# A change to a kernel

A Trainium2 kernel in raw Bass. Each change is traced through the code before it is run; then its result is given, and at the end why.

## The inputs

The reference program's inputs, by name, type and shape:

~~~text
x: float32 [1250, 512]
src: int32 [21250]
dst: int32 [21250]
L0_gnn_eps: float32 []
L0_gnn_W1: float32 [512, 1024]
L0_gnn_b1: float32 [1024]
L0_gnn_g1: float32 [1024]
L0_gnn_be1: float32 [1024]
L0_gnn_W2: float32 [1024, 512]
L0_gnn_b2: float32 [512]
L0_gnn_g2: float32 [512]
L0_gnn_be2: float32 [512]
L1_gnn_W1: float32 [512, 256]
L1_gnn_b1: float32 [256]
L1_gnn_W2: float32 [256, 512]
L1_gnn_b2: float32 [512]
~~~

## The kernel

This version passes the check below. Parts that the changes do not touch are left out, as marked.

~~~python
from contextlib import ExitStack
import concourse.bass as bass
from concourse import mybir
from concourse.alu_op_type import AluOpType as ALU
F32 = mybir.dt.float32
F32R = mybir.dt.float32r
BF16 = mybir.dt.bfloat16
I32 = mybir.dt.int32
ACT = mybir.ActivationFunctionType
AX_X = mybir.AxisListType.X
P = 128
EPS = 1e-5
BANK = 512
def cdiv(a, b):
    return -(-a // b)
def gnn_kernel(nc, x, src, dst, eps, w1, b1, g1, be1, w2, b2, g2, be2, lw1, lb1, lw2, lb2, out, at_spill):
    N, D = x.shape
    (E,) = src.shape
    H = w1.shape[1]
    L = lw1.shape[1]
    NT = cdiv(N, P)
    rows = [min(P, N - P * k) for k in range(NT)]
    DT, HT, LT = D // P, H // P, L // P
    WIN = 10
    NW = N // WIN
    RUN = 2 * P
    WG = 5
    NG = NW // WG
    KEYS = NT * WIN
    GCOLS = WG * KEYS
    ER = NW
    EC = E // ER
    assert N % WIN == 0 and NW % WG == 0 and E % ER == 0 and GCOLS <= BANK and NW <= P
    CH = [(0, 250), (250, 750), (750, 1250)]
    CHG = [5, 15, 25]
    assert CH[-1][1] == N and all(g * WG * WIN == c[1] for g, c in zip(CHG, CH))
    BT = HT + DT
    BIG = 4096.0
    ctx = ExitStack()
    with ctx:
        def sem(name):
            return ctx.enter_context(nc.semaphore(name))
        base = cdiv(nc.sbuf_base, 64) * 64
        KB = 1024
        R_X, R_X2, R_AT = base, base + 20 * KB, base + 60 * KB
        R_H0 = R_AT + cdiv(NT * N * 4, 64) * 64
        R_W = R_H0 + 2 * DT * N * 4
        R_HOT = R_W + 32 * KB
        R_MISC = R_HOT + 2 * cdiv(N * 4, 64) * 64
        cursor = [R_MISC]
        def at(name, shape, dt, offset):
            return nc.alloc_sbuf_tensor_at(name, shape, dt, offset=offset)
        def misc(name, shape, dt):
            n = 4 if dt != BF16 else 2
            for s in shape[1:]:
                n *= s
            o = cursor[0]
            cursor[0] += cdiv(n, 32) * 32
            return at(name, shape, dt, o)
# ... lines 60 to 64 left out
        AT = at("AT", [P, NT, N], F32R, R_AT)
# ... lines 66 to 78 left out
        lw2l = at("lw2l", [P, LT, D], F32R, R_H0 + DT * N * 4 + 12 * KB)
        lw1h = at("lw1h", [P, DT, L], F32R, R_HOT)
        lw1l = at("lw1l", [P, DT, L], F32R, R_HOT + 4 * KB)
        ATr = [at("ATr0", [P, 8, N], F32, R_X2), at("ATr1", [P, NT - 8, N], F32, R_W + 20 * KB)]
        A = at("A", [P, NT, N], F32R, R_AT)
        uh = at("uh", [P, NT, L], F32R, R_W)
        ul = at("ul", [P, NT, L], F32R, R_W + 10 * KB)
        vh = at("vh", [P, LT, N], F32R, R_H0)
# ... lines 87 to 92 left out
        TMP = [R_W]
        def tmp(name, shape, dt):
            o = TMP[0]
            TMP[0] += cdiv(shape[1] * 4, 32) * 32
            return at(name, shape, dt, o)
# ... lines 98 to 103 left out
        after = tmp("after", [P, NW], F32)
# ... lines 105 to 112 left out
        over = tmp("over", [P, RUN], F32)
# ... lines 114 to 122 left out
        ident = misc("ident", [P, P], F32)
# ... lines 124 to 138 left out
        lb1h = misc("lb1h", [1, L], F32R)
        lb1l = misc("lb1l", [1, L], F32R)
        b2_all = misc("b2_all", [P, D], F32)
        deg = misc("deg", [P, NT], F32)
        deg1 = misc("deg1", [P, NT], F32)
        stats = misc("stats", [P, 18], F32)
        mv = misc("mv", [P, 2], F32)
# ... lines 146 to 152 left out
        u32 = misc("u32", [P, 2, L], F32)
        xth = at("xth", [P, 2, D], F32R, R_H0 + DT * N * 4)
        xtl = at("xtl", [P, 2, D], F32R, R_H0 + DT * N * 4 + 4 * KB)
        assert cursor[0] <= nc.sbuf_usable_end, (cursor[0], nc.sbuf_usable_end)
        ps = ctx.enter_context(nc.psum_tensor("ps", [P, 8, BANK], F32))
        dst_in, prev_in, src_in, eps_in_s, par_in, lb1_in, b2_in = (
            sem(n) for n in ("dst_in", "prev_in", "src_in", "eps_in_s", "par_in", "lb1_in", "b2_in"))
        x_in, w1_in, w2_in, lw_in, x_again = (sem(n) for n in ("x_in", "w1_in", "w2_in", "lw_in", "x_again"))
        spilled, AT_in, stored = sem("spilled"), sem("AT_in"), sem("stored")
        prev_set, const, ident_set = sem("prev_set"), sem("const"), sem("ident_set")
        dve = sem("dve")
        pool = sem("pool")
# ... lines 165 to 169 left out
        hot, built, AT_set = sem("hot"), sem("built"), sem("AT_set")
        gen_hot, gen_used, gen_sum, gen_copied = (
            sem(n) for n in ("gen_hot", "gen_used", "gen_sum", "gen_copied"))
        h0_sum, h0h_set, h0l_set = sem("h0_sum"), sem("h0h_set"), sem("h0l_set")
        z_sum, var_set, std_set, aff_set, act_set = (
            sem(n) for n in ("z_sum", "var_set", "std_set", "aff_set", "act_set"))
        a1h_set, a1l_set, a1l_last, w2h_set, w2l_set, deg_set = (
            sem(n) for n in ("a1h_set", "a1l_set", "a1l_last", "w2h_set", "w2l_set", "deg_set"))
        lwh_set, lwl_set = sem("lwh_set"), sem("lwl_set")
        h2_T, ln_var, ln_std_s, ln_aff, x1_set, x1_T, xth_set, xtl_set = (
            sem(n) for n in ("h2_T", "ln_var", "ln_std_s", "ln_aff", "x1_set", "x1_T", "xth_set", "xtl_set"))
        u_sum, u32_set, uh_set, ul_set, loops_set, A_T, A_set = (
            sem(n) for n in ("u_sum", "u32_set", "uh_set", "ul_set", "loops_set", "A_T", "A_set"))
        v_sum, vh_set, vl_set, base_set = sem("v_sum"), sem("vh_set"), sem("vl_set"), sem("base_set")
        y_sum, r2_set, ln2_var, ln2_std, ln2_aff, out_set = (
            sem(n) for n in ("y_sum", "r2_set", "ln2_var", "ln2_std", "ln2_aff", "out_set"))
        full = P * (N // P)
        def zbank(t, n):
            return 2 + 3 * (t % 2) + n
        def a1(part, kt):
            return part[kt // (HT // 2)][:, kt % (HT // 2), :]
        def atr(k):
            return ATr[0][:, k, :] if k < 8 else ATr[1][:, k - 8, :]
        NI = len(CH) * DT
        units = [(c * DT + d, k) for c in range(len(CH)) for d in range(DT) for k in range(NT)]
        per = DT * NT
# ... lines 196 to 204 left out
        def _(sp):
            sp.dma_start(dst_i[0:ER, :], dst.rearrange("(p f) -> p f", p=ER)).then_inc(dst_in, 16)
            sp.wait_ge(prev_set, 1)
            with nc.allow_non_contiguous_dma("one column of the edge rows"):
                sp.dma_start(prev_i[1:ER, :], dst.rearrange("(p f) -> p f", p=ER)[0:ER - 1, EC - 1:EC]
                             ).then_inc(prev_in, 16)
            half = NT // 2
            sp.dma_start(xs[:, 0:half, :], x[0:half * P, :].rearrange("(t p) d -> p t d", p=P)).then_inc(x_in, 16)
            sp.dma_start(xs[:, half:NT - 1, :], x[half * P:full, :].rearrange("(t p) d -> p t d", p=P)
                         ).then_inc(x_in, 16)
            sp.dma_start(xs[0:rows[-1], NT - 1, :], x[full:N, :]).then_inc(x_in, 16)
            sp.dma_start(src_i[0:ER, :], src.rearrange("(p f) -> p f", p=ER)).then_inc(src_in, 16)
            sp.dma_start(b2_all[:, :], lb2.rearrange("(o d) -> o d", o=1).broadcast_to([P, D])).then_inc(b2_in, 16)
            sp.dma_start(lb1r[:, :], lb1.rearrange("(o d) -> o d", o=1)).then_inc(lb1_in, 16)
            sp.wait_ge(xh_set, NT)
            sp.wait_ge(xl_set, NT)
            sp.dma_start(w1s[:, :, :], w1.rearrange("(k p) n -> p k n", p=P)).then_inc(w1_in, 16)
            sp.wait_ge(w1h_set, 1)
            sp.wait_ge(w1l_set, DT)
            sp.dma_start(w2s[:, :, :], w2.rearrange("(k p) n -> p k n", p=P)).then_inc(w2_in, 16)
            sp.wait_ge(AT_set, NG)
            sp.dma_start(at_spill, AT[:, :, :].bitcast(F32).rearrange("p k n -> p (k n)")).then_inc(spilled, 16)
            sp.wait_ge(z_sum, HT)
            sp.dma_start(lws[:, :, :], lw1.rearrange("(k p) n -> p k n", p=P)).then_inc(lw_in, 16)
            sp.dma_start(lw2s[:, :, :], lw2.rearrange("(k p) n -> p k n", p=P)).then_inc(lw_in, 16)
            sp.wait_ge(w2h_set, HT)
            sp.wait_ge(w2l_set, HT)
            sp.dma_start(xs[:, 0:NT - 1, :], x[0:full, :].rearrange("(t p) d -> p t d", p=P)).then_inc(x_again, 16)
            sp.dma_start(xs[0:rows[-1], NT - 1, :], x[full:N, :]).then_inc(x_again, 16)
            sp.wait_ge(z_sum, BT)
            sp.wait_ge(spilled, 16)
            sp.dma_start(ATr[0][:, :, :], at_spill[:, 0:8 * N].rearrange("p (k n) -> p k n", n=N)).then_inc(AT_in, 16)
            sp.dma_start(ATr[1][:, :, :], at_spill[:, 8 * N:NT * N].rearrange("p (k n) -> p k n", n=N)
                         ).then_inc(AT_in, 16)
            for k in range(NT):
                sp.wait_ge(out_set, k + 1)
                sp.dma_start(out[P * k:P * k + rows[k], :], xs[0:rows[k], k, :]).then_inc(stored, 16)
            sp.wait_ge(stored, 16 * NT)
            sp.wait_ge(src_in, 16)
        @block.gpsimd
        def _(pl):
            n = [0]
            def link(ins):
                n[0] += 1
                ins.then_inc(pool, 1)
                pl.wait_ge(pool, n[0])
# ... lines 251 to 270 left out
            nc.gpsimd.indirect_dma_start(run_s[0:NW, :], None, src.rearrange("(e o) -> e o", o=1),
                                         bass.IndirectOffsetOnAxis(ap=start_i[0:NW, :], axis=0)).then_inc(run_s_in, 16)
            for k in range(NT):
                pl.wait_ge(xh_set, k + 1)
                nc.gpsimd.tensor_tensor(xl[0:rows[k], k, :], xs[0:rows[k], k, :],
                                        xh[0:rows[k], k, :].bitcast(F32), ALU.subtract).then_inc(xl_set, 1)
            pl.wait_ge(w1h_set, 1)
            for d in range(DT):
                nc.gpsimd.tensor_tensor(wl[:, :, d * P:d * P + P], w1s[:, d, :].rearrange("p (m c) -> p m c", c=P),
                                        wh[:, :, d * P:d * P + P].bitcast(F32), ALU.subtract).then_inc(w1l_set, 1)
            for t in range(HT):
                pl.wait_ge(w2h_set, t + 1)
                nc.gpsimd.tensor_tensor(wl[:, t, :], w2s[:, t, :], wh[:, t, :].bitcast(F32),
                                        ALU.subtract).then_inc(w2l_set, 1)
                if t < HT - 1:
                    pl.wait_ge(a1h_set, t + 1)
                    nc.gpsimd.tensor_tensor(a1(a1l, t), a32[t % 2][:, :], a1(a1h, t).bitcast(F32),
                                            ALU.subtract).then_inc(a1l_set, 1)
            pl.wait_ge(lwh_set, 3)
            nc.gpsimd.tensor_tensor(lw1l[:, :, :], lws[:, :, :], lw1h[:, :, :].bitcast(F32),
                                    ALU.subtract).then_inc(lwl_set, 1)
            nc.gpsimd.tensor_tensor(lw2l[:, :, :], lw2s[:, :, :], lw2h[:, :, :].bitcast(F32),
                                    ALU.subtract).then_inc(lwl_set, 1)
            nc.gpsimd.tensor_tensor(lb1l[:, :], lb1r[:, :], lb1h[:, :].bitcast(F32),
                                    ALU.subtract).then_inc(lwl_set, 1)
            def loops(k):
                s = atr(k)[0:rows[k], P * k:P * k + rows[k]]
                nc.gpsimd.tensor_tensor(s, s, ident[0:rows[k], 0:rows[k]], ALU.add).then_inc(loops_set, 1)
            def u_low(k):
                pl.wait_ge(uh_set, k + 1)
                nc.gpsimd.tensor_tensor(ul[0:rows[k], k, :], u32[0:rows[k], k % 2, :],
                                        uh[0:rows[k], k, :].bitcast(F32), ALU.subtract).then_inc(ul_set, 1)
            for k in range(NT):
                u_low(k)
                if k == 3:
                    pl.wait_ge(AT_in, 32)
                    for j in range(NT):
                        loops(j)
        @block.scalar
        def _(act):
            for r, (v, t) in enumerate(((b1, HT), (g1, HT), (be1, HT), (b2, DT), (g2, DT), (be2, DT))):
                r0 = r * HT if r < 3 else 3 * HT + (r - 3) * DT
                act.dma_start(par_r[r0:r0 + t, :], v.rearrange("(t p) -> t p", p=P)).then_inc(par_in, 16)
            act.dma_start(eps_in[:, :], eps.rearrange("(o d) -> o d", o=1).broadcast_to([P, 1])).then_inc(eps_in_s, 16)
            for k in range(NT):
                if k == 0 or k == NT // 2 or k == NT - 1:
                    act.wait_ge(x_in, 48)
                nc.scalar.activation(xh[0:rows[k], k, :], xs[0:rows[k], k, :], ACT.Copy).then_inc(xh_set, 1)
            def group_out(g):
                act.wait_ge(built, g + 1)
                nc.scalar.activation(
                    AT[:, :, g * WG * WIN:(g + 1) * WG * WIN].rearrange("p k (w d) -> p k w d", w=WG),
                    ps[:, g % 2, 0:GCOLS].rearrange("p (w k d) -> p k w d", w=WG, k=NT), ACT.Copy
                ).then_inc(AT_set, 1)
            def h0_high(i):
                c, d = divmod(i, DT)
                c0, c1 = CH[c]
                act.wait_ge(h0_sum, i + 1)
                nc.scalar.activation(h0h[:, d, c0:c1], ps[:, 2 + i % 6, 0:c1 - c0], ACT.Copy).then_inc(h0h_set, 1)
# ... lines 330 to 351 left out
            def affine(t):
                act.wait_ge(var_set, t + 1)
                nc.scalar.activation(std[:, :], mv[:, 1:2], ACT.Sqrt, bias=epsc[:, :]).then_inc(std_set, 1)
                act.wait_ge(aff_set, t + 1)
                o = a32[t % 2][:, :] if t < HT else h2[:, t - HT, :]
                if t < HT and t >= 2:
                    act.wait_ge(a1l_set, t - 1)
                if t == HT:
                    act.wait_ge(z_sum, HT)
                z0 = zbank(t, 0)
                n0 = CH[0][1]
                nc.scalar.activation(o[:, 0:n0], ps[:, z0, 0:n0], ACT.Relu, bias=col[:, 3:4],
                                     scale=col[:, 2:3]).then_inc(act_set, 1)
                nc.scalar.activation(o[:, n0:N].rearrange("p (b c) -> p b c", b=2),
                                     ps[:, z0 + 1:z0 + 3, 0:(N - n0) // 2], ACT.Relu, bias=col[:, 3:4],
                                     scale=col[:, 2:3]).then_inc(act_set, 1)
            def w2_high(t):
                act.wait_ge(z_sum, t + 1)
                if t == 0:
                    act.wait_ge(w2_in, 16)
                nc.scalar.activation(wh[:, t, :], w2s[:, t, :], ACT.Copy).then_inc(w2h_set, 1)
            for t in range(HT):
                affine(t)
                if t == 0:
                    act.wait_ge(h0_sum, NI)
                if t == HT // 2:
                    act.wait_ge(spilled, 16)
                    act.wait_ge(deg_set, 1)
                act.wait_ge(act_set, 2 * t + 2)
                nc.scalar.activation(a1(a1h, t), a32[t % 2][:, :], ACT.Copy).then_inc(a1h_set, 1)
                w2_high(t)
            act.wait_ge(lw_in, 32)
            act.wait_ge(lb1_in, 16)
            act.wait_ge(a1l_set, HT - 1)
            act.wait_ge(a1l_last, 1)
            nc.scalar.activation(lw1h[:, :, :], lws[:, :, :], ACT.Copy).then_inc(lwh_set, 1)
            nc.scalar.activation(lw2h[:, :, :], lw2s[:, :, :], ACT.Copy).then_inc(lwh_set, 1)
            nc.scalar.activation(lb1h[:, :], lb1r[:, :], ACT.Copy).then_inc(lwh_set, 1)
            for t in range(HT, BT):
                affine(t)
            def ln_root(k):
                act.wait_ge(ln_var, k + 1)
                r = rows[k]
                nc.scalar.activation(ln_std[0:r, k % 2:k % 2 + 1], ln_mv[0:r, k % 2, 1:2], ACT.Sqrt,
                                     bias=epsc[0:r, :]).then_inc(ln_std_s, 1)
            def ln_apply(k):
                act.wait_ge(ln_aff, k + 1)
                r = rows[k]
                nc.scalar.activation(xs[0:r, k, :], xs[0:r, k, :], ACT.Identity, bias=ln_r[0:r, k % 2, 1:2],
                                     scale=ln_r[0:r, k % 2, 0:1]).then_inc(x1_set, 1)
            def xt_high(k):
                r = rows[k]
                act.wait_ge(x1_T, k + 1)
                if k == 0:
                    act.wait_ge(lwl_set, 3)
                if k >= 2:
                    act.wait_ge(u_sum, k - 1)
                nc.scalar.activation(xth[:, k % 2, :].rearrange("p (d c) -> p d c", c=P)[:, :, 0:r],
                                     ps[:, 2 + k % 2, :].rearrange("p (d c) -> p d c", c=P)[:, :, 0:r],
                                     ACT.Copy).then_inc(xth_set, 1)
            def u_relu(k):
                r = rows[k]
                act.wait_ge(u_sum, k + 1)
                if k >= 2:
                    act.wait_ge(ul_set, k - 1)
                nc.scalar.activation(u32[0:r, k % 2, :], ps[0:r, 4 + k % 2, 0:L], ACT.Relu).then_inc(u32_set, 1)
                act.wait_ge(u32_set, k + 1)
                nc.scalar.activation(uh[0:r, k, :], u32[0:r, k % 2, :], ACT.Copy).then_inc(uh_set, 1)
            def A_out(j):
                kd, q = divmod(j, 3)
                act.wait_ge(A_T, j + 1)
                c0, c1 = q * BANK, min(N, (q + 1) * BANK)
                nc.scalar.activation(A[0:rows[kd], kd, c0:c1], ps[0:rows[kd], 6 + j % 2, 0:c1 - c0],
                                     ACT.Copy).then_inc(A_set, 1)
            for s in range(NT + 3):
                if 0 <= s - 1 < NT:
                    ln_apply(s - 1)
# ... lines 429 to 431 left out
                    xt_high(s - 2)
                if 0 <= s - 3 < NT:
                    u_relu(s - 3)
                if s >= 7:
                    for j in range(5 * (s - 7), 5 * (s - 6)):
                        A_out(j)
            for i in range(LT * len(CH)):
                m, c = divmod(i, len(CH))
                c0, c1 = CH[c]
                act.wait_ge(v_sum, i + 1)
                nc.scalar.activation(vh[:, m, c0:c1], ps[:, i, 0:c1 - c0], ACT.Copy).then_inc(vh_set, 1)
            def ln2_root(k):
                act.wait_ge(ln2_var, k + 1)
                r = rows[k]
                nc.scalar.activation(ln_std[0:r, k % 2:k % 2 + 1], ln_mv[0:r, k % 2, 1:2], ACT.Sqrt,
                                     bias=epsc[0:r, :]).then_inc(ln2_std, 1)
            def ln2_apply(k):
                act.wait_ge(ln2_aff, k + 1)
                r = rows[k]
                nc.scalar.activation(xs[0:r, k, :], xs[0:r, k, :], ACT.Identity, bias=ln_r[0:r, k % 2, 1:2],
                                     scale=ln_r[0:r, k % 2, 0:1]).then_inc(out_set, 1)
# ... lines 453 to 458 left out
        def _(v):
            n = [0]
            def link(ins):
                n[0] += 1
                ins.then_inc(dve, 1)
                v.wait_ge(dve, n[0])
# ... lines 465 to 509 left out
            def one_hots(g):
                if g >= 2:
                    v.wait_ge(built, g - 1)
                w = slice(g * WG, (g + 1) * WG)
                nc.vector.tensor_tensor(
                    hot_s[g % 2][:, :, :, :], iota2[:, None, :, :].broadcast_to([P, WG, P, 2]),
                    loT[:, w, None, :].broadcast_to([P, WG, P, 2]), ALU.is_equal).then_inc(hot, 1)
                nc.vector.tensor_tensor(
                    hot_k[g % 2][:, :, :, :], iota2[:, None, 0:KEYS, :].broadcast_to([P, WG, KEYS, 2]),
                    keyT[:, w, None, :].broadcast_to([P, WG, KEYS, 2]), ALU.is_equal).then_inc(hot, 1)
            def h0_low(i):
                c, d = divmod(i, DT)
                c0, c1 = CH[c]
                v.wait_ge(h0h_set, i + 1)
                nc.vector.tensor_tensor(h0l[:, d, c0:c1], ps[:, 2 + i % 6, 0:c1 - c0],
                                        h0h[:, d, c0:c1].bitcast(F32), ALU.subtract).then_inc(h0l_set, 1)
# ... lines 526 to 560 left out
            def batch_norm(t):
                v.wait_ge(z_sum, t + 1)
                if t == 0:
                    v.wait_ge(par_set, 1)
                i = t if t < HT else t + 2 * HT
                step = HT if t < HT else DT
                b, g, be = (par[:, i + j * step:i + j * step + 1] for j in range(3))
                for c, (c0, c1) in enumerate(CH):
                    link(nc.vector.bn_stats(stats[:, 6 * c:6 * c + 6], ps[:, zbank(t, c), 0:c1 - c0]))
                nc.vector.bn_aggr(mv[:, :], stats[:, :]).then_inc(var_set, 1)
                v.wait_ge(var_set, t + 1)
                link(nc.vector.tensor_tensor(col[:, 0:1], mv[:, 0:1], b, ALU.add))
                link(nc.vector.tensor_tensor(col[:, 1:2], b, col[:, 0:1], ALU.subtract))
                v.wait_ge(std_set, t + 1)
                link(nc.vector.reciprocal(rstd[:, :], std[:, :]))
                if t >= 1:
                    v.wait_ge(act_set, 2 * t)
                link(nc.vector.tensor_tensor(col[:, 2:3], rstd[:, :], g, ALU.mult))
                nc.vector.scalar_tensor_tensor(out=col[:, 3:4], in0=col[:, 1:2], scalar=col[:, 2:3], in1=be,
                                               op0=ALU.mult, op1=ALU.add).then_inc(aff_set, 1)
            degs = [0, 3, 6, 8, 10]
            for t in range(HT):
                batch_norm(t)
                if t < len(degs) - 1:
                    a, b = degs[t], degs[t + 1]
                    link(nc.vector.tensor_reduce(deg[:, a:b], AT[:, a:b, :].bitcast(F32), AX_X, ALU.add))
                    if t == len(degs) - 2:
                        nc.vector.tensor_scalar(deg1[:, :], deg[:, :], 1.0, None, ALU.add).then_inc(deg_set, 1)
            v.wait_ge(a1h_set, HT)
            nc.vector.tensor_tensor(a1(a1l, HT - 1), a32[(HT - 1) % 2][:, :], a1(a1h, HT - 1).bitcast(F32),
                                    ALU.subtract).then_inc(a1l_last, 1)
            for t in range(HT, BT):
                batch_norm(t)
            def ln_stats(k):
                r = rows[k]
                v.wait_ge(h2_T, k + 1)
                link(nc.vector.scalar_tensor_tensor(out=xs[0:r, k, :], in0=xs[0:r, k, :], scalar=2.0,
                                                    in1=ps[0:r, k % 2, :], op0=ALU.mult, op1=ALU.add))
                link(nc.vector.bn_stats(ln_s[0:r, k % 2, :], xs[0:r, k, :]))
                nc.vector.bn_aggr(ln_mv[0:r, k % 2, :], ln_s[0:r, k % 2, :]).then_inc(ln_var, 1)
            def ln_scale(k, root, done):
                r = rows[k]
                v.wait_ge(root, k + 1)
                link(nc.vector.reciprocal(ln_r[0:r, k % 2, 0:1], ln_std[0:r, k % 2:k % 2 + 1]))
                nc.vector.scalar_tensor_tensor(out=ln_r[0:r, k % 2, 1:2], in0=ln_mv[0:r, k % 2, 0:1], scalar=-1.0,
                                               in1=ln_r[0:r, k % 2, 0:1], op0=ALU.mult, op1=ALU.mult).then_inc(done, 1)
            def xt_low(k):
                r = rows[k]
                v.wait_ge(xth_set, k + 1)
                nc.vector.tensor_tensor(xtl[:, k % 2, :].rearrange("p (d c) -> p d c", c=P)[:, :, 0:r],
                                        ps[:, 2 + k % 2, :].rearrange("p (d c) -> p d c", c=P)[:, :, 0:r],
                                        xth[:, k % 2, :].rearrange("p (d c) -> p d c", c=P)[:, :, 0:r].bitcast(F32),
                                        ALU.subtract).then_inc(xtl_set, 1)
# ... lines 614 to 623 left out
            def base(k):
                r = rows[k]
                v.wait_ge(x1_T, k + 1)
                nc.vector.scalar_tensor_tensor(out=xs[0:r, k, :], in0=b2_all[0:r, :], scalar=deg1[0:r, k:k + 1],
                                               in1=xs[0:r, k, :], op0=ALU.mult, op1=ALU.add).then_inc(base_set, 1)
            v.wait_ge(b2_in, 16)
            v.wait_ge(deg_set, 1)
            for i in range(LT * len(CH)):
                for k in range(2 * i, min(NT, 2 * i + 2)):
                    base(k)
# ... lines 634 to 638 left out
            def ln2_stats(k):
                r = rows[k]
                v.wait_ge(y_sum, k + 1)
                v.wait_ge(base_set, k + 1)
                nc.vector.tensor_tensor(xs[0:r, k, :], ps[0:r, (6 + k) % 8, :], xs[0:r, k, :], ALU.add).then_inc(r2_set, 1)
                v.wait_ge(r2_set, k + 1)
                link(nc.vector.bn_stats(ln_s[0:r, k % 2, :], xs[0:r, k, :]))
                nc.vector.bn_aggr(ln_mv[0:r, k % 2, :], ln_s[0:r, k % 2, :]).then_inc(ln2_var, 1)
# ... lines 647 to 654 left out
        def _(pe):
# ... lines 656 to 670 left out
            def build(g):
                pe.wait_ge(hot, 2 * g + 2)
                if g >= 2:
                    pe.wait_ge(AT_set, g - 1)
                for w in range(WG):
                    for c in range(2):
                        last = mm(ps[:, g % 2, w * KEYS:(w + 1) * KEYS], hot_s[g % 2][:, w, :, c],
                                  hot_k[g % 2][:, w, :, c], start=(c == 0), stop=(c == 1))
                last.then_inc(built, 1)
            def aggregate(i, k):
                c, d = divmod(i, DT)
                c0, c1 = CH[c]
                r = rows[k]
                o = ps[:, 2 + i % 6, 0:c1 - c0]
                if k == 0:
                    pe.wait_ge(AT_set, CHG[c])
                    if i == 0:
                        pe.wait_ge(diag_set, 1)
                    if i >= 6:
                        pe.wait_ge(h0l_set, i - 5)
                if i == 0:
                    pe.wait_ge(xl_set, k + 1)
                ds = slice(d * P, d * P + P)
                a, b = max(c0, P * k), min(c1, P * k + r)
                parts = [(xh, AT[0:r, k, c0:c1], o), (xl, AT[0:r, k, c0:c1], o)]
                if a < b:
                    dc = slice(a - P * k, b - P * k)
                    oo = ps[:, 2 + i % 6, a - c0:b - c0]
                    parts += [(xh, diag_h[0:r, dc], oo), (xl, diag_h[0:r, dc], oo), (xh, diag_l[0:r, dc], oo)]
                for j, (part, rhs, oo) in enumerate(parts):
                    last = mm(oo, part[0:r, k, ds], rhs, start=(k == 0 and j == 0),
                              stop=(k == NT - 1 and j == len(parts) - 1), skip_group_check=True)
                if k == NT - 1:
                    last.then_inc(h0_sum, 1)
# ... lines 705 to 711 left out
            with pe.Else():
                with pe.Fori(0, NT) as h:
# ... lines 714 to 724 left out
                    for c, (c0, c1) in enumerate(CH):
                        last = mm(ps[:, 2 + c, 0:c1 - c0], gen_0[0:ER, 0:P], gen_0[0:ER, 0:c1 - c0], start=False,
                                  stop=True, skip_group_check=True)
                    last.then_inc(gen_sum, 1)
                for u in units[0:(len(CH) - 1) * per]:
                    aggregate(*u)
            for u in tail_units:
                aggregate(*u)
            pe.wait_ge(w1l_set, DT)
            for t in range(HT):
                if t >= 2:
                    pe.wait_ge(act_set, 2 * t - 2)
                for c, (c0, c1) in enumerate(CH):
                    if t == 0:
                        pe.wait_ge(h0l_set, max(DT * (c + 1), 7 + c))
                    for d in range(DT):
                        for j, (w, h) in enumerate(((wh, h0h), (wl, h0h), (wh, h0l))):
                            last = mm(ps[:, zbank(t, c), 0:c1 - c0], w[:, t, d * P:d * P + P], h[:, d, c0:c1],
                                      start=(d == 0 and j == 0), stop=(d == DT - 1 and j == 2))
                last.then_inc(z_sum, 1)
            for t in range(HT, BT):
                m = t - HT
                pe.wait_ge(act_set, 2 * t - 2)
                for k in range(HT):
                    if t == HT:
                        pe.wait_ge(w2l_set, k + 1)
                        if k < HT - 1:
# ... lines 752 to 756 left out
                            last = mm(ps[:, zbank(t, c), 0:c1 - c0], w[:, k, m * P:m * P + P],
                                      a1(a, k)[:, c0:c1], start=(k == 0 and j == 0),
                                      stop=(k == HT - 1 and j == 2))
                last.then_inc(z_sum, 1)
            def h2_rows(k):
                r = rows[k]
                if k == 0:
                    pe.wait_ge(act_set, 2 * BT)
                if k >= 2:
                    pe.wait_ge(ln_var, k - 1)
                for m in range(DT):
                    last = nc.tensor.transpose(ps[0:r, k % 2, m * P:m * P + P], h2[:, m, P * k:P * k + r], ident[:, :])
                last.then_inc(h2_T, 1)
            def x1_cols(k):
                r = rows[k]
                pe.wait_ge(x1_set, k + 1)
                if k >= 2:
                    pe.wait_ge(xtl_set, k - 1)
                for d in range(DT):
                    last = nc.tensor.transpose(ps[:, 2 + k % 2, d * P:d * P + r], xs[0:r, k, d * P:d * P + P],
                                               ident[0:r, 0:r])
                last.then_inc(x1_T, 1)
            def hidden(k):
                r = rows[k]
                pe.wait_ge(xtl_set, k + 1)
                if k == 0:
                    pe.wait_ge(lwl_set, 3)
                if k >= 2:
                    pe.wait_ge(u32_set, k - 1)
                o = ps[0:r, 4 + k % 2, 0:L]
                mm(o, one_r[:, 0:r], lb1h[:, :], start=True, stop=False)
                mm(o, one_r[:, 0:r], lb1l[:, :], start=False, stop=False)
                for d in range(DT):
                    for j, (xt, w) in enumerate(((xth, lw1h), (xtl, lw1h), (xth, lw1l))):
                        last = mm(o, xt[:, k % 2, d * P:d * P + r], w[:, d, :], start=False,
                                  stop=(d == DT - 1 and j == 2))
                last.then_inc(u_sum, 1)
            def A_rows(j):
                kd, q = divmod(j, 3)
                if j == 0:
                    pe.wait_ge(loops_set, NT)
                if j >= 2:
                    pe.wait_ge(A_set, j - 1)
                for hi in range(4 * q, min(NT, 4 * q + 4)):
                    o = (hi - 4 * q) * P
                    last = nc.tensor.transpose(ps[0:rows[kd], 6 + j % 2, o:o + rows[hi]],
                                               atr(hi)[0:rows[hi], P * kd:P * kd + rows[kd]],
                                               ident[0:rows[hi], 0:rows[hi]])
                last.then_inc(A_T, 1)
            for s in range(NT + 3):
                if s < NT:
                    h2_rows(s)
                if 0 <= s - 2 < NT:
                    x1_cols(s - 2)
                if 0 <= s - 3 < NT:
                    hidden(s - 3)
                if s >= 7:
                    for j in range(5 * (s - 7), 5 * (s - 6)):
                        A_rows(j)
            for m in range(LT):
                for c, (c0, c1) in enumerate(CH):
                    i = m * len(CH) + c
                    for k in range(NT):
                        r = rows[k]
                        if i == 0:
                            pe.wait_ge(ul_set, k + 1)
                            pe.wait_ge(A_set, 3 * k + 3)
                        for j, part in enumerate((uh, ul)):
                            last = mm(ps[:, i, 0:c1 - c0], part[0:r, k, m * P:m * P + P], A[0:r, k, c0:c1],
                                      start=(k == 0 and j == 0), stop=(k == NT - 1 and j == 1))
                    last.then_inc(v_sum, 1)
            for k in range(NT):
                r = rows[k]
                ch = next(c for c, (c0, c1) in enumerate(CH) if P * k + r <= c1)
                pe.wait_ge(vl_set, (LT - 1) * len(CH) + ch + 1)
                b = (6 + k) % 8
                if k >= 2:
# ... lines 834 to 841 left out
_INS = ["x", "src", "dst", "L0_gnn_eps", "L0_gnn_W1", "L0_gnn_b1", "L0_gnn_g1", "L0_gnn_be1", "L0_gnn_W2",
        "L0_gnn_b2", "L0_gnn_g2", "L0_gnn_be2", "L1_gnn_W1", "L1_gnn_b1", "L1_gnn_W2", "L1_gnn_b2"]
def kernel(**inputs):
# ... lines 845 to 848 left out
    arrays, args = {}, []
    for name in _INS:
        a = np.ascontiguousarray(inputs[name]).reshape(np.shape(inputs[name]) or (1,))
        arrays[f"in_{name}"] = a
        args.append(nc.dram_tensor(f"in_{name}", a.shape, mybir.dt.from_np(a.dtype), kind="ExternalInput").ap())
    n, d = inputs["x"].shape
    args.append(nc.dram_tensor("out_0", (n, d), F32, kind="ExternalOutput").ap())
    args.append(nc.dram_tensor("at_spill", (P, cdiv(n, P) * n), F32, kind="Internal").ap())
    gnn_kernel(nc, *args)
    r = run_bass_kernel_spmd(nc, [arrays], core_ids=[0])
    return r.results[0]["out_0"]
~~~

## The check

Each version is built for the chip and then run in the instruction-level simulator with its race detector on. The run must end, and the outputs must be finite and agree with the reference within bounds. A version can fail by a data race, a semaphore race, a deadlock, NaN or inf, wrong values, a read of memory that it has not written, or a refusal by the build. The simulator fills memory that was never written with NaN and refuses most reads of bytes that still belong to an earlier tile.

## Change 1, to the kernel above

~~~diff
--- before.py
+++ after.py
@@ -13,7 +13,7 @@
 BANK = 512
 def cdiv(a, b):
     return -(-a // b)
-def gnn_kernel(nc, x, src, dst, eps, w1, b1, g1, be1, w2, b2, g2, be2, lw1, lb1, lw2, lb2, out, at_spill):
+def gnn_kernel(nc, x, src, dst, eps, w1, b1, g1, be1, w2, b2, g2, be2, lw1, lb1, lw2, lb2, out, a_spill):
     N, D = x.shape
     (E,) = src.shape
     H = w1.shape[1]
@@ -79,8 +79,7 @@
         lw2l = at("lw2l", [P, LT, D], F32R, R_H0 + DT * N * 4 + 12 * KB)
         lw1h = at("lw1h", [P, DT, L], F32R, R_HOT)
         lw1l = at("lw1l", [P, DT, L], F32R, R_HOT + 4 * KB)
-        ATr = [at("ATr0", [P, 8, N], F32, R_X2), at("ATr1", [P, NT - 8, N], F32, R_W + 20 * KB)]
-        A = at("A", [P, NT, N], F32R, R_AT)
+        A = [at("A0", [P, 8, N], F32R, R_X2), at("A1", [P, NT - 8, N], F32R, R_AT)]
         uh = at("uh", [P, NT, L], F32R, R_W)
         ul = at("ul", [P, NT, L], F32R, R_W + 10 * KB)
         vh = at("vh", [P, LT, N], F32R, R_H0)
@@ -139,7 +138,6 @@
         lb1h = misc("lb1h", [1, L], F32R)
         lb1l = misc("lb1l", [1, L], F32R)
         b2_all = misc("b2_all", [P, D], F32)
-        deg = misc("deg", [P, NT], F32)
         deg1 = misc("deg1", [P, NT], F32)
         stats = misc("stats", [P, 18], F32)
         mv = misc("mv", [P, 2], F32)
@@ -153,12 +151,16 @@
         u32 = misc("u32", [P, 2, L], F32)
         xth = at("xth", [P, 2, D], F32R, R_H0 + DT * N * 4)
         xtl = at("xtl", [P, 2, D], F32R, R_H0 + DT * N * 4 + 4 * KB)
+        stage = [at(f"stage{i}", [P, BANK], F32, R_X + (16 + 2 * i) * KB) for i in range(2)]
+        stage += [misc(f"stage{i}", [P, BANK], F32) for i in range(2, 5)]
         assert cursor[0] <= nc.sbuf_usable_end, (cursor[0], nc.sbuf_usable_end)
         ps = ctx.enter_context(nc.psum_tensor("ps", [P, 8, BANK], F32))
         dst_in, prev_in, src_in, eps_in_s, par_in, lb1_in, b2_in = (
             sem(n) for n in ("dst_in", "prev_in", "src_in", "eps_in_s", "par_in", "lb1_in", "b2_in"))
         x_in, w1_in, w2_in, lw_in, x_again = (sem(n) for n in ("x_in", "w1_in", "w2_in", "lw_in", "x_again"))
-        spilled, AT_in, stored = sem("spilled"), sem("AT_in"), sem("stored")
+        stored = sem("stored")
+        spilled = [sem(f"spilled{i}") for i in range(len(stage))]
+        A_in = [sem(f"A_in{i}") for i in range(cdiv(NT, 2))]
         prev_set, const, ident_set = sem("prev_set"), sem("const"), sem("ident_set")
         dve = sem("dve")
         pool = sem("pool")
@@ -178,8 +180,9 @@
         lwh_set, lwl_set = sem("lwh_set"), sem("lwl_set")
         h2_T, ln_var, ln_std_s, ln_aff, x1_set, x1_T, xth_set, xtl_set = (
             sem(n) for n in ("h2_T", "ln_var", "ln_std_s", "ln_aff", "x1_set", "x1_T", "xth_set", "xtl_set"))
-        u_sum, u32_set, uh_set, ul_set, loops_set, A_T, A_set = (
-            sem(n) for n in ("u_sum", "u32_set", "uh_set", "ul_set", "loops_set", "A_T", "A_set"))
+        u_sum, u32_set, uh_set, ul_set = (sem(n) for n in ("u_sum", "u32_set", "uh_set", "ul_set"))
+        loops_set, A_T, A_act, A_dve, a1_first_used = (
+            sem(n) for n in ("loops_set", "A_T", "A_act", "A_dve", "a1_first_used"))
         v_sum, vh_set, vl_set, base_set = sem("v_sum"), sem("vh_set"), sem("vl_set"), sem("base_set")
         y_sum, r2_set, ln2_var, ln2_std, ln2_aff, out_set = (
             sem(n) for n in ("y_sum", "r2_set", "ln2_var", "ln2_std", "ln2_aff", "out_set"))
@@ -188,8 +191,19 @@
             return 2 + 3 * (t % 2) + n
         def a1(part, kt):
             return part[kt // (HT // 2)][:, kt % (HT // 2), :]
-        def atr(k):
-            return ATr[0][:, k, :] if k < 8 else ATr[1][:, k - 8, :]
+        def a_rows(k):
+            return A[0][:, k, :] if k < 8 else A[1][:, k - 8, :]
+        AQ = cdiv(N, BANK)
+        NJ = NT * AQ
+        JT = 6
+        assert NJ % JT == 0 and NJ // JT <= HT // 2 + 1 and NJ % len(stage) == 0
+        def part_cols(j):
+            q = j % AQ
+            return q * BANK, min(N, (q + 1) * BANK)
+        def part_out(j):
+            c0, c1 = part_cols(j)
+            r = rows[j // AQ]
+            return stage[j % len(stage)][0:r, 0:c1 - c0], ps[0:r, j % 2, 0:c1 - c0]
         NI = len(CH) * DT
         units = [(c * DT + d, k) for c in range(len(CH)) for d in range(DT) for k in range(NT)]
         per = DT * NT
@@ -222,20 +236,31 @@
             sp.wait_ge(w1h_set, 1)
             sp.wait_ge(w1l_set, DT)
             sp.dma_start(w2s[:, :, :], w2.rearrange("(k p) n -> p k n", p=P)).then_inc(w2_in, 16)
-            sp.wait_ge(AT_set, NG)
-            sp.dma_start(at_spill, AT[:, :, :].bitcast(F32).rearrange("p k n -> p (k n)")).then_inc(spilled, 16)
+            for j in range(NJ):
+                sp.wait_ge((A_act, A_dve)[j % 2], j // 2 + 1)
+                kd = j // AQ
+                c0, c1 = part_cols(j)
+                sp.dma_start(a_spill[P * kd:P * kd + rows[kd], c0:c1], part_out(j)[0]
+                             ).then_inc(spilled[j % len(stage)], 16)
             sp.wait_ge(z_sum, HT)
             sp.dma_start(lws[:, :, :], lw1.rearrange("(k p) n -> p k n", p=P)).then_inc(lw_in, 16)
             sp.dma_start(lw2s[:, :, :], lw2.rearrange("(k p) n -> p k n", p=P)).then_inc(lw_in, 16)
+            for i in range(len(stage)):
+                sp.wait_ge(spilled[i], 16 * (NJ // len(stage)))
             sp.wait_ge(w2h_set, HT)
             sp.wait_ge(w2l_set, HT)
             sp.dma_start(xs[:, 0:NT - 1, :], x[0:full, :].rearrange("(t p) d -> p t d", p=P)).then_inc(x_again, 16)
             sp.dma_start(xs[0:rows[-1], NT - 1, :], x[full:N, :]).then_inc(x_again, 16)
-            sp.wait_ge(z_sum, BT)
-            sp.wait_ge(spilled, 16)
-            sp.dma_start(ATr[0][:, :, :], at_spill[:, 0:8 * N].rearrange("p (k n) -> p k n", n=N)).then_inc(AT_in, 16)
-            sp.dma_start(ATr[1][:, :, :], at_spill[:, 8 * N:NT * N].rearrange("p (k n) -> p k n", n=N)
-                         ).then_inc(AT_in, 16)
+            sp.wait_ge(a1_first_used, 1)
+            for i, k in enumerate(range(0, NT, 2)):
+                if k == 8:
+                    sp.wait_ge(z_sum, BT)
+                if rows[k + 1] == P:
+                    sp.dma_start(A[0][:, k:k + 2, :].bitcast(F32), a_spill[P * k:P * k + 2 * P, :].rearrange(
+                        "(t p) n -> p t n", p=P)).then_inc(A_in[i], 16)
+                else:
+                    sp.dma_start(a_rows(k).bitcast(F32), a_spill[P * k:P * k + P, :]).then_inc(A_in[i], 16)
+                    sp.dma_start(a_rows(k + 1)[0:rows[k + 1], :].bitcast(F32), a_spill[P * k + P:N, :]).then_inc(A_in[i], 16)
             for k in range(NT):
                 sp.wait_ge(out_set, k + 1)
                 sp.dma_start(out[P * k:P * k + rows[k], :], xs[0:rows[k], k, :]).then_inc(stored, 16)
@@ -278,6 +303,11 @@
             for d in range(DT):
                 nc.gpsimd.tensor_tensor(wl[:, :, d * P:d * P + P], w1s[:, d, :].rearrange("p (m c) -> p m c", c=P),
                                         wh[:, :, d * P:d * P + P].bitcast(F32), ALU.subtract).then_inc(w1l_set, 1)
+            pl.wait_ge(h0_sum, NI)
+            for k in range(NT):
+                own = AT[0:rows[k], k, P * k:P * k + rows[k]]
+                nc.gpsimd.tensor_tensor(own, own.bitcast(F32), ident[0:rows[k], 0:rows[k]], ALU.add
+                                        ).then_inc(loops_set, 1)
             for t in range(HT):
                 pl.wait_ge(w2h_set, t + 1)
                 nc.gpsimd.tensor_tensor(wl[:, t, :], w2s[:, t, :], wh[:, t, :].bitcast(F32),
@@ -293,19 +323,12 @@
                                     ALU.subtract).then_inc(lwl_set, 1)
             nc.gpsimd.tensor_tensor(lb1l[:, :], lb1r[:, :], lb1h[:, :].bitcast(F32),
                                     ALU.subtract).then_inc(lwl_set, 1)
-            def loops(k):
-                s = atr(k)[0:rows[k], P * k:P * k + rows[k]]
-                nc.gpsimd.tensor_tensor(s, s, ident[0:rows[k], 0:rows[k]], ALU.add).then_inc(loops_set, 1)
             def u_low(k):
                 pl.wait_ge(uh_set, k + 1)
                 nc.gpsimd.tensor_tensor(ul[0:rows[k], k, :], u32[0:rows[k], k % 2, :],
                                         uh[0:rows[k], k, :].bitcast(F32), ALU.subtract).then_inc(ul_set, 1)
             for k in range(NT):
                 u_low(k)
-                if k == 3:
-                    pl.wait_ge(AT_in, 32)
-                    for j in range(NT):
-                        loops(j)
         @block.scalar
         def _(act):
             for r, (v, t) in enumerate(((b1, HT), (g1, HT), (be1, HT), (b2, DT), (g2, DT), (be2, DT))):
@@ -370,16 +393,31 @@
                 if t == 0:
                     act.wait_ge(w2_in, 16)
                 nc.scalar.activation(wh[:, t, :], w2s[:, t, :], ACT.Copy).then_inc(w2h_set, 1)
+            def A_out(j):
+                act.wait_ge(A_T, j + 1)
+                if j >= len(stage):
+                    act.wait_ge(spilled[j % len(stage)], 16 * (j // len(stage)))
+                o, i = part_out(j)
+                nc.scalar.activation(o, i, ACT.Copy).then_inc(A_act, 1)
+            for j in range(0, JT, 2):
+                A_out(j)
             for t in range(HT):
                 affine(t)
+                more = list(range((t + 1) * JT, min(NJ, (t + 2) * JT), 2))
+                if more:
+                    A_out(more[0])
                 if t == 0:
                     act.wait_ge(h0_sum, NI)
                 if t == HT // 2:
-                    act.wait_ge(spilled, 16)
-                    act.wait_ge(deg_set, 1)
+                    act.wait_ge(A_T, NJ)
+                    act.wait_ge(deg_set, NT)
                 act.wait_ge(act_set, 2 * t + 2)
                 nc.scalar.activation(a1(a1h, t), a32[t % 2][:, :], ACT.Copy).then_inc(a1h_set, 1)
+                for j in more[1:2]:
+                    A_out(j)
                 w2_high(t)
+                for j in more[2:]:
+                    A_out(j)
             act.wait_ge(lw_in, 32)
             act.wait_ge(lb1_in, 16)
             act.wait_ge(a1l_set, HT - 1)
@@ -417,12 +455,6 @@
                 nc.scalar.activation(u32[0:r, k % 2, :], ps[0:r, 4 + k % 2, 0:L], ACT.Relu).then_inc(u32_set, 1)
                 act.wait_ge(u32_set, k + 1)
                 nc.scalar.activation(uh[0:r, k, :], u32[0:r, k % 2, :], ACT.Copy).then_inc(uh_set, 1)
-            def A_out(j):
-                kd, q = divmod(j, 3)
-                act.wait_ge(A_T, j + 1)
-                c0, c1 = q * BANK, min(N, (q + 1) * BANK)
-                nc.scalar.activation(A[0:rows[kd], kd, c0:c1], ps[0:rows[kd], 6 + j % 2, 0:c1 - c0],
-                                     ACT.Copy).then_inc(A_set, 1)
             for s in range(NT + 3):
                 if 0 <= s - 1 < NT:
                     ln_apply(s - 1)
@@ -432,9 +464,6 @@
                     xt_high(s - 2)
                 if 0 <= s - 3 < NT:
                     u_relu(s - 3)
-                if s >= 7:
-                    for j in range(5 * (s - 7), 5 * (s - 6)):
-                        A_out(j)
             for i in range(LT * len(CH)):
                 m, c = divmod(i, len(CH))
                 c0, c1 = CH[c]
@@ -578,14 +607,25 @@
                 link(nc.vector.tensor_tensor(col[:, 2:3], rstd[:, :], g, ALU.mult))
                 nc.vector.scalar_tensor_tensor(out=col[:, 3:4], in0=col[:, 1:2], scalar=col[:, 2:3], in1=be,
                                                op0=ALU.mult, op1=ALU.add).then_inc(aff_set, 1)
-            degs = [0, 3, 6, 8, 10]
+            def A_out(j):
+                v.wait_ge(A_T, j + 1)
+                if j >= len(stage):
+                    v.wait_ge(spilled[j % len(stage)], 16 * (j // len(stage)))
+                o, i = part_out(j)
+                nc.vector.tensor_copy(o, i).then_inc(A_dve, 1)
+            v.wait_ge(loops_set, NT)
+            for j in range(1, JT, 2):
+                A_out(j)
             for t in range(HT):
                 batch_norm(t)
-                if t < len(degs) - 1:
-                    a, b = degs[t], degs[t + 1]
-                    link(nc.vector.tensor_reduce(deg[:, a:b], AT[:, a:b, :].bitcast(F32), AX_X, ALU.add))
-                    if t == len(degs) - 2:
-                        nc.vector.tensor_scalar(deg1[:, :], deg[:, :], 1.0, None, ALU.add).then_inc(deg_set, 1)
+                more = list(range((t + 1) * JT + 1, min(NJ, (t + 2) * JT), 2))
+                for i in range(3):
+                    for j in more[i:i + 1]:
+                        A_out(j)
+                    k = 3 * t + i
+                    if k < NT:
+                        nc.vector.tensor_reduce(deg1[:, k:k + 1], AT[:, k, :].bitcast(F32), AX_X,
+                                                ALU.add).then_inc(deg_set, 1)
             v.wait_ge(a1h_set, HT)
             nc.vector.tensor_tensor(a1(a1l, HT - 1), a32[(HT - 1) % 2][:, :], a1(a1h, HT - 1).bitcast(F32),
                                     ALU.subtract).then_inc(a1l_last, 1)
@@ -627,7 +667,7 @@
                 nc.vector.scalar_tensor_tensor(out=xs[0:r, k, :], in0=b2_all[0:r, :], scalar=deg1[0:r, k:k + 1],
                                                in1=xs[0:r, k, :], op0=ALU.mult, op1=ALU.add).then_inc(base_set, 1)
             v.wait_ge(b2_in, 16)
-            v.wait_ge(deg_set, 1)
+            v.wait_ge(deg_set, NT)
             for i in range(LT * len(CH)):
                 for k in range(2 * i, min(NT, 2 * i + 2)):
                     base(k)
@@ -730,6 +770,17 @@
                     aggregate(*u)
             for u in tail_units:
                 aggregate(*u)
+            def A_rows(j):
+                kd, q = divmod(j, AQ)
+                pe.wait_ge(loops_set, kd + 1)
+                if j >= 2:
+                    pe.wait_ge((A_act, A_dve)[j % 2], j // 2)
+                for ks in range(4 * q, min(NT, 4 * q + 4)):
+                    o = (ks - 4 * q) * P
+                    last = nc.tensor.transpose(ps[0:rows[kd], j % 2, o:o + rows[ks]],
+                                               AT[0:rows[ks], ks, P * kd:P * kd + rows[kd]].bitcast(F32),
+                                               ident[0:rows[ks], 0:rows[ks]])
+                last.then_inc(A_T, 1)
             pe.wait_ge(w1l_set, DT)
             for t in range(HT):
                 if t >= 2:
@@ -741,11 +792,18 @@
                         for j, (w, h) in enumerate(((wh, h0h), (wl, h0h), (wh, h0l))):
                             last = mm(ps[:, zbank(t, c), 0:c1 - c0], w[:, t, d * P:d * P + P], h[:, d, c0:c1],
                                       start=(d == 0 and j == 0), stop=(d == DT - 1 and j == 2))
-                last.then_inc(z_sum, 1)
-            for t in range(HT, BT):
+                    if c == len(CH) - 1:
+                        last.then_inc(z_sum, 1)
+                    for j in range(t * JT + 2 * c, min(NJ, t * JT + 2 * c + 2)):
+                        A_rows(j)
+            half = HT // 2
+            runs = [(t, 0, HT) for t in range(HT, BT - 2)]
+            runs += [(t, k0, k0 + half) for k0 in (0, half) for t in (BT - 2, BT - 1)]
+            for t, k0, k1 in runs:
                 m = t - HT
-                pe.wait_ge(act_set, 2 * t - 2)
-                for k in range(HT):
+                if k0 == 0:
+                    pe.wait_ge(act_set, 2 * t - 2)
+                for k in range(k0, k1):
                     if t == HT:
                         pe.wait_ge(w2l_set, k + 1)
                         if k < HT - 1:
@@ -757,7 +815,10 @@
                             last = mm(ps[:, zbank(t, c), 0:c1 - c0], w[:, k, m * P:m * P + P],
                                       a1(a, k)[:, c0:c1], start=(k == 0 and j == 0),
                                       stop=(k == HT - 1 and j == 2))
-                last.then_inc(z_sum, 1)
+                if k1 == HT:
+                    last.then_inc(z_sum, 1)
+                elif t == BT - 1:
+                    last.then_inc(a1_first_used, 1)
             def h2_rows(k):
                 r = rows[k]
                 if k == 0:
@@ -791,18 +852,6 @@
                         last = mm(o, xt[:, k % 2, d * P:d * P + r], w[:, d, :], start=False,
                                   stop=(d == DT - 1 and j == 2))
                 last.then_inc(u_sum, 1)
-            def A_rows(j):
-                kd, q = divmod(j, 3)
-                if j == 0:
-                    pe.wait_ge(loops_set, NT)
-                if j >= 2:
-                    pe.wait_ge(A_set, j - 1)
-                for hi in range(4 * q, min(NT, 4 * q + 4)):
-                    o = (hi - 4 * q) * P
-                    last = nc.tensor.transpose(ps[0:rows[kd], 6 + j % 2, o:o + rows[hi]],
-                                               atr(hi)[0:rows[hi], P * kd:P * kd + rows[kd]],
-                                               ident[0:rows[hi], 0:rows[hi]])
-                last.then_inc(A_T, 1)
             for s in range(NT + 3):
                 if s < NT:
                     h2_rows(s)
@@ -810,9 +859,6 @@
                     x1_cols(s - 2)
                 if 0 <= s - 3 < NT:
                     hidden(s - 3)
-                if s >= 7:
-                    for j in range(5 * (s - 7), 5 * (s - 6)):
-                        A_rows(j)
             for m in range(LT):
                 for c, (c0, c1) in enumerate(CH):
                     i = m * len(CH) + c
@@ -820,9 +866,9 @@
                         r = rows[k]
                         if i == 0:
                             pe.wait_ge(ul_set, k + 1)
-                            pe.wait_ge(A_set, 3 * k + 3)
+                            pe.wait_ge(A_in[k // 2], 16 if rows[k - k % 2 + 1] == P else 32)
                         for j, part in enumerate((uh, ul)):
-                            last = mm(ps[:, i, 0:c1 - c0], part[0:r, k, m * P:m * P + P], A[0:r, k, c0:c1],
+                            last = mm(ps[:, i, 0:c1 - c0], part[0:r, k, m * P:m * P + P], a_rows(k)[0:r, c0:c1],
                                       start=(k == 0 and j == 0), stop=(k == NT - 1 and j == 1))
                     last.then_inc(v_sum, 1)
             for k in range(NT):
@@ -853,7 +899,7 @@
         args.append(nc.dram_tensor(f"in_{name}", a.shape, mybir.dt.from_np(a.dtype), kind="ExternalInput").ap())
     n, d = inputs["x"].shape
     args.append(nc.dram_tensor("out_0", (n, d), F32, kind="ExternalOutput").ap())
-    args.append(nc.dram_tensor("at_spill", (P, cdiv(n, P) * n), F32, kind="Internal").ap())
+    args.append(nc.dram_tensor("a_spill", (n, n), F32, kind="Internal").ap())
     gnn_kernel(nc, *args)
     r = run_bass_kernel_spmd(nc, [arrays], core_ids=[0])
     return r.results[0]["out_0"]
~~~

### Trace

1. Hunks in order.
- The signature and DRAM tensor become `a_spill`, (1250, 1250).
- `ATr` and the old `A` are replaced by `A` = A0 [P,8,N] at R_X2 and A1 [P,2,N] at R_AT. `deg` goes.
- Five `stage` tiles are added, two at R_X+16/18 KB and three in misc.
- Semaphores: `spilled[5]`, `A_in[5]`, `A_act`, `A_dve`, `a1_first_used` come in. `AT_in` and `A_set` go.
- Helpers `a_rows`, `part_cols`, `part_out` (PSUM banks 0/1).
- SP: 30 spill DMAs, then reloads of A.
- Pool: `loops` now act on AT, after `h0_sum`.
- ACT takes even `A_out(j)`, DVE odd ones. `deg1` is reduced directly.
- PE: `A_rows` sits inside the first z loop, and the second z loop is split by `runs`. The v phase waits on `A_in`.

2. Constants. NT=10, N=1250, rows[9]=98. `uh` spans 10 KB, so L=256 and LT=2. DT=4 follows from xs (20 KB). HT=8 and BT=12 fit the 32 KB of wh and wl. AQ=3, NJ=30, JT=6: 30%6=0, 30//6=5 <= 5, 30%5=0. The asserts hold.

3. Space. The fixed regions are 61440+50048+40000+32768+10112 = 194368 bytes. Misc grows by 6144 less 64. Lines that allocate misc are left out, so the total cannot be formed. The visible misc tiles (ident, lb1h/l, b2_all, u32, stats) come to about 7 KB, with about 18 KB available below 208 KiB less the base. No overflow is shown.

4. Do stage0/1 collide in R_X? They cover bytes 16 to 20 KB, the tail of xs. w1s and w2s at [P,4,1024] and [P,8,512] fp32 are 16 KB each; their placement lines are left out, but their waits fit R_X. The first stage writes follow A_T, hence `loops_set`, hence all `xl_set` and `h0_sum`, so xs is dead. xs is reloaded only after `sp.wait_ge(spilled[i], 16 * (NJ // len(stage)))`, which is 96 on each. Closed.

5. Pool's add. `pl.wait_ge(h0_sum, NI)` with NI=12 follows every aggregate read of AT, and PE had waited AT_set up to 25, so ACT's writes are ordered too. For k=9, AT[0:98, 9, 1152:1250] with ident 98x98 matches. in0 is bitcast F32 and out is F32R, SBUF only, the form already used for xl. Is ident ready this early? Its writer is left out; diag_set gates the aggregates and by its name depends on ident. Nothing shown contradicts it.

6. PE transposes. j=0: kd=0, q=0, ks 0..3 into bank 0, 512 columns. j=17: kd=5, q=2, ks 8 and 9, columns 0..226 of bank 1, which matches `part_cols` 1024..1250. j=29: kd=9, 98 rows, 226 columns. AT is bitcast to F32 against the F32 ident with an F32 output, as legal as `h2_rows`. `pe.wait_ge((A_act, A_dve)[j % 2], j // 2)`: j=2 needs A_act 1 (reader of j=0), j=3 needs A_dve 1, j=29 needs A_dve 14 (reader of j=27). Banks 0/1 are disjoint from z banks 2..7.

7. Can the stages be overwritten early? `A_out(5)` on DVE waits spilled[0]>=16, DMA 0. `A_out(16)` waits spilled[1]>=48: DMAs 1, 6, 11. `A_out(29)` waits spilled[4]>=80: DMAs 4, 9, 14, 19, 24. Only one DMA per semaphore is in flight, so counts cannot mix. SP waits A_act or A_dve at j//2+1 before each read.

8. Deadlock. ACT starts with 0,2,4; DVE with 1,3,5; PE at t=0 produces 0..5, posting z_sum before j=4. ACT affine(0) needs batch_norm(0), which follows `A_out(5)`, whose DMA 0 needs only `A_out(0)`. ACT `A_out(6)` needs PE t=1, which waits on no act_set. A_rows(9) needs A_dve 4, `A_out(7)`, after batch_norm(0). `A_out(10)` needs A_rows(10), which needs A_act 5 from `A_out(8)`, issued earlier.
Middle: PE t=3 waits act_set 4, affine(1), which is before ACT's `A_out(18)`. Last: `A_out(24)` needs PE t=4, which waits act_set 6, affine(2), already past. At ACT t=4, `A_T` 30 needs A_rows(29), which needs DVE `A_out(27)`; that follows batch_norm(3), satisfied by affine(3). deg_set reaches 10 at DVE t=3, i=0. No cycle.

9. Second-half a1 tiles over AT. ACT now waits `A_T, NJ` and `deg_set, NT`, so transposes and reductions are done. `deg1` reduces AT with the diagonal already added, after `v.wait_ge(loops_set, NT)`, so it equals the old deg+1.

10. Split runs: (8,0,8), (9,0,8), (10,0,4), (11,0,4), (10,4,8), (11,4,8). t=10 accumulates in banks 2..4, t=11 in 5..7, so the interleaved groups share no zero region. t=11 waits act_set 20, affine(9), the last reader of 5..7. z_sum posts 11 then 12 at the k1=8 runs. `a1_first_used` posts after (11,0,4). The Trainium skill states matmuls complete in program order, so k 0..3 are all read. DVE for t=10 waits z_sum 11, and ACT for t=10 waits var_set 11. Closed.

11. Reload. k=0,2,4,6 write A0 (40000 bytes, the first a1 halves) after `a1_first_used`. k=8 waits z_sum 12 and writes A1. A_in[4] gets 32, and PE waits 32 for k=8 and 9, 16 otherwise. SP has already waited all spills, so the DRAM read is ordered. Every row and column of a_spill is written.
Does F32R `A` written through `.bitcast(F32)` by DMA stay legal for matmul? Bits are small integers, exact, and with the bitcast no cast DMA arises. Whether the builder demands an F32R-rounding producer is not shown.

12. Removed `A_set` waits. v phase bank 0 was read last by ln_stats(8), ordered through ln_aff, x1_set and x1_cols(8); bank 1 likewise through k=9. Banks 2..3 follow xtl_set 10, banks 4..5 follow ul_set 10.
h2_rows reuses banks 0/1 after `act_set` 24. ACT's `A_out(28)` is earlier on the same FIFO, and DVE's `A_out(29)` precedes batch_norm(11), whose aff_set gates that act_set. The skill calls both queues strict FIFO.

13. Does anything else live in R_X2 during the v phase, where A0 now stays? The line for `vl` is left out. h2's 20000 bytes in R_H0 are free for vh and vl at 10000 each. Nothing printed puts another tile in R_X2.

14. Weighing. No fault was found. The riskiest new access is the DMA into A0 while PE still runs the second half of t=10 and 11; `sp.wait_ge(a1_first_used, 1)` closes it. Remaining doubts are the misc space total and the builder's view of a DMA-written F32R operand. The forecast is a pass.

Verdict before the run: it passes the check (chance of passing: 79 in 100).

### Result

The version passed the check.

## Why change 1 passed

A near version failed with a data race:

~~~text
RaceCondition: Single-core race (core 0)
WRITE(xs_49) without proper synchronization with prior op READ(stage1_145) that updates spilled1 to 96, but this WRITE only waited on spilled1 >= 80. Both are SDMA packets (numbered per (queue, engine) ring, over the whole run, in the order their producers registered them): prior is packets on HWDGE queue of SP (qSPDynamicHW) engines 0,1,2,3,4,5,6,7,8,9,10,11,12,13,14,15 (#36 on engine 0); current is packets on HWDGE queue of SP (qSPDynamicHW) engines 0,1,2,3,4,5,6,7,8,9,10,11,12,13 (#43 on engine 0): the two DMAs spray these bytes over their engines differently (or the simulator does not know [cut]
[cut]
~~~

From that version to this one:

~~~diff
--- before.py
+++ after.py
@@ -246,10 +246,10 @@
             sp.dma_start(lws[:, :, :], lw1.rearrange("(k p) n -> p k n", p=P)).then_inc(lw_in, 16)
             sp.dma_start(lw2s[:, :, :], lw2.rearrange("(k p) n -> p k n", p=P)).then_inc(lw_in, 16)
+            for i in range(len(stage)):
+                sp.wait_ge(spilled[i], 16 * (NJ // len(stage)))
             sp.wait_ge(w2h_set, HT)
             sp.wait_ge(w2l_set, HT)
             sp.dma_start(xs[:, 0:NT - 1, :], x[0:full, :].rearrange("(t p) d -> p t d", p=P)).then_inc(x_again, 16)
             sp.dma_start(xs[0:rows[-1], NT - 1, :], x[full:N, :]).then_inc(x_again, 16)
-            for i in range(len(stage)):
-                sp.wait_ge(spilled[i], 16 * (NJ // len(stage)))
             sp.wait_ge(a1_first_used, 1)
             for i, k in enumerate(range(0, NT, 2)):
~~~

The weak place is the R_X tail. `stage` 0 and 1 sit at `R_X + (16 + 2 * i) * KB`, and the x reload later overwrites that tail. In the passing version SP waits `spilled[i], 16 * (NJ // len(stage))`, which is 96 on each, before both `xs` DMAs.

The near version had the same waits after those DMAs. Its message names a WRITE of xs against the READ of stage1 that takes spilled1 to 96. That read is the sixth stage-1 spill (j = 1, 6, 11, 16, 21, 26), so j=26. The 80 that was seen comes from `A_out(26)`, which waits for five spills; SP inherits it through `A_act`. SP had issued spill 26, but nothing awaited its completion before the `xs` DMAs.

The write on engines 0 to 13 is likely the 98-row DMA: 14 is the largest divisor of 98 up to 16, and tile 9 occupies bytes 18 to 20 KB, which is stage1. The read used 16 engines. The nine-tile DMA over stage0 also came before the wait for 96, but the message does not name it. It and spill 25 both span 128 partitions, so the different spray that the message cites may not apply there (not run alone).

The deciding rule comes from the skill's DMA page and agrees with the message: nothing orders DMAs across engines, and only the full semaphore count shows completion. Issue order on SP's queue therefore does not protect the bytes.

On a chip. No chip run of this version is shown, and a pass in the simulator leaves that open.

The trace in hindsight. Step 4 decided it: it placed stage0/1 in the tail of xs and closed the reload with the wait for 96 on each semaphore, exactly the lines that the near version had moved. Step 7's counts (48 for `A_out(16)`, 80 for `A_out(29)`) recount correctly. 

Steps 2, 3, 4, 5, 11 and 13 rest partly on left-out lines: the sizes and places of xs, w1s, w2s, h2, vl and the a1 halves, the writer of ident, and the misc total. The pass settles step 3's space doubt and step 11's doubt about the builder accepting A written through `.bitcast(F32)`. It also bears out the unseen placements, for this check only.

To carry over. When staging tiles overlay a buffer that a later DMA refills, check that the issuing engine waits for the full count of the last spill from each overlaid tile before that refill; being later on the same queue does not order it when the two DMAs spray the bytes over their engines differently.
